# A change to a kernel

A Trainium2 kernel in raw Bass. Each change is traced through the code before it is run; then its result is given, and at the end why.

## The inputs

From the reference program:

~~~python
kernel_name = 'mk_seq_postln_d1_jaxref_r8_f9c096'
~~~

The reference program's inputs, by name, type and shape:

~~~text
L0_attn_x: float32 [4, 512, 512]
L0_attn_A_log: float32 [512, 16]
L0_attn_D: float32 [512]
L0_attn_x_proj_w: float32 [48, 512]
L0_attn_dt_proj_w: float32 [512, 16]
L0_attn_dt_proj_b: float32 [512]
L0_ffn_gate_wq: int32 [1792, 512]
L0_ffn_gate_scale: float32 [1792]
L0_ffn_up_wq: int32 [1792, 512]
L0_ffn_up_scale: float32 [1792]
L0_ffn_down_wq: int32 [512, 1792]
L0_ffn_down_scale: float32 [512]
~~~

## The kernel

This version passes the check below.

~~~python
import concourse.bass as bass
from concourse import mybir
from contextlib import ExitStack
P = 128
BATCH, SEQ, D = 4, 512, 512
TC, KC = SEQ // P, D // P
NS, RK = 16, 16
XR = RK + 2 * NS
INTER = 1792
OT = INTER // P
SLOTS = NS
EPS = 1e-5
X_UP = 2048.0
W_MAX = 128.0
H_BOUND = (1.02 * D * W_MAX) ** 2
H_TOP = 60000.0
fp32, fp16, i32 = mybir.dt.float32, mybir.dt.float16, mybir.dt.int32
ALU = mybir.AluOpType
ACT = mybir.ActivationFunctionType
AXX = mybir.AxisListType.X
ds = bass.ds
def build(nc, x_d, xc_d, A_log, Dw, xproj, dtw, dt_b, wg, gs, wu, us, wd, dscale, identity, out):
    ctx = ExitStack()
    with ctx:
        def sb(name, shape, dt=fp32):
            return ctx.enter_context(nc.sbuf_tensor(name, shape, dt))
        def sem(name):
            return ctx.enter_context(nc.semaphore(name))
        ident = sb("ident", [P, P])
        A = sb("A", [P, KC, NS])
        D1 = sb("D1", [P, D])
        ds_bc = sb("ds_bc", [P, D])
        xw = sb("xw", [P, KC, XR])
        dtw_sb = sb("dtw_sb", [RK + 1, D])
        gs_sb = sb("gs_sb", [P, OT])
        us_sb = sb("us_sb", [P, OT])
        small = sb("small", [P, 5])
        gu = sb("gu", [P, OT])
        neg_half = sb("neg_half", [P, TC])
        wg16 = sb("wg16", [P, KC, INTER], fp16)
        wu16 = sb("wu16", [P, KC, INTER], fp16)
        wd16 = sb("wd16", [P, OT, D], fp16)
        x_tok = sb("x_tok", [P, TC, D])
        x_chan = sb("x_chan", [P, KC, SEQ])
        dt_chan = sb("dt_chan", [P, KC, SEQ])
        u_chan = sb("u_chan", [P, KC, SEQ])
        C_next = sb("C_next", [P, TC, NS])
        C_cur = sb("C_cur", [P, TC, NS])
        acc = sb("acc", [P, TC, D])
        x2 = sb("x2", [P, TC, D])
        ybuf = sb("ybuf", [P, TC, D])
        st = sb("st", [P, TC, 6])
        mv = sb("mv", [P, TC, 2])
        rstd = sb("rstd", [P, TC])
        st2 = sb("st2", [P, 6])
        mv2 = sb("mv2", [P, 2])
        ve2 = sb("ve2", [P, TC])
        nm2 = sb("nm2", [P, TC])
        rstd2 = sb("rstd2", [P, TC])
        nmr2 = sb("nmr2", [P, TC])
        Bb = sb("Bb", [P, 4, SEQ])
        dBx = sb("dBx", [P, 2, KC, SEQ])
        dA = sb("dA", [P, 2, KC, SEQ])
        h = sb("h", [P, 2, KC, SEQ])
        xh = sb("xh", [P, KC, SEQ], fp16)
        xl = sb("xl", [P, KC, SEQ], fp16)
        sh = sb("sh", [P, 4, SEQ])
        hp = sb("hp", [P, 2, OT, SEQ], fp16)
        stage = hp[:].rearrange("p a b c -> p (a b c)").bitcast(i32)
        dt_next = sh
        xh32 = xh[:].rearrange("p a b -> p (a b)").bitcast(fp32).rearrange("p (a b) -> p a b", a=2)
        xl32 = xl[:].rearrange("p a b -> p (a b)").bitcast(fp32).rearrange("p (a b) -> p a b", a=2)
        e_sp, t_sp = [xh32[:, 0, :], xl32[:, 0, :]], [xh32[:, 1, :], xl32[:, 1, :]]
        dtin = ybuf[0:RK + 1, 3, :]
        xp = ybuf[0:XR, 2, :]
        H = [ctx.enter_context(nc.psum_tensor(f"psH{i}", [P, D], fp32)) for i in range(2)]
        F = ctx.enter_context(nc.psum_tensor("psF", [P, 4, 512], fp32))
        G = [ctx.enter_context(nc.psum_tensor(f"psG{i}", [P, 512], fp32)) for i in range(2)]
        B_dram = nc.dram_tensor("B_rows", (2, NS, SEQ), fp32, kind="Internal").ap()
        def sems(*names):
            return [sem(n) for n in names]
        const_in, scale_in, x_in, xc_in, al_in, out_done, b_out = sems(
            "const_in", "scale_in", "x_in", "xc_in", "al_in", "out_done", "b_out")
        b_in = sems("b_in0", "b_in1", "b_in2", "b_in3")
        A_exp, A_set, D1_set, nh_set, zero_set = sems("A_exp", "A_set", "D1_set", "nh_set", "zero_set")
        c_gu, c_sq, c_max, c_par, c_all, c_pow, c_set, c_inv, scales_set = sems(
            "c_gu", "c_sq", "c_max", "c_par", "c_all", "c_pow", "c_set", "c_inv", "scales_set")
        went_on = sem("went_on")
        w_conv = sem("w_conv")
        dBx_ready, scan_done = sems("dBx_ready", "scan_done")
        dA_ready, H_done, acc_done = sems("dA_ready", "H_done", "acc_done")
        xp_ps, ones_set, xp_set, c_ps, cn_set, dt_cur, u_set, C_set, xd_set = sems(
            "xp_ps", "ones_set", "xp_set", "c_ps", "cn_set", "dt_cur", "u_set", "C_set", "xd_set")
        z_ps, z_abs, e_set, w1_set, r_set, ln_set, l_set, dt_set = sems(
            "z_ps", "z_abs", "e_set", "w1_set", "r_set", "ln_set", "l_set", "dt_set")
        ln1_st, ln1_mv, ln1_ve, ln1_rstd, x2_set, x2T_ps, xh_set, xl_set = sems(
            "ln1_st", "ln1_mv", "ln1_ve", "ln1_rstd", "x2_set", "x2T_ps", "xh_set", "xl_set")
        gate_ps, up_ps, silu_set, h_set, hh_set, hl_set = sems(
            "gate_ps", "up_ps", "silu_set", "h_set", "hh_set", "hl_set")
        down_ps, ds_done, y_set, ln2_st, ln2_mv, ln2_ve, ln2_rstd, ln2_nmr, out_set = sems(
            "down_ps", "ds_done", "y_set", "ln2_st", "ln2_mv", "ln2_ve", "ln2_rstd", "ln2_nmr", "out_set")
        block = ctx.enter_context(nc.Block())
        def wait(eng, s, value):
            if not isinstance(value, int) or value > 0:
                eng.wait_ge(s, value)
        def apart(eng):
            eng.sem_inc(went_on, 1)
        def w_chunks():
            for k in range(KC):
                yield wg[k * P:(k + 1) * P, :], wg16[:, k, :]
                yield wu[k * P:(k + 1) * P, :], wu16[:, k, :]
            for t0 in range(0, OT, 3):
                n = min(3, OT - t0)
                yield (wd.rearrange("(t p) d -> p t d", p=P)[:, t0:t0 + n, :],
                       wd16[:, t0:t0 + n, :])
        CH = list(w_chunks())
        CHW = INTER
        NST = OT * SEQ // CHW
        stage_in = [sem(f"stage_in{i}") for i in range(NST)]
        def place(i, dst):
            if len(dst.shape) == 2:
                return stage[:, (i % NST) * CHW:(i % NST) * CHW + INTER]
            n = dst.shape[1]
            return stage[:, (i % NST) * CHW:(i % NST) * CHW + n * D].rearrange("p (t d) -> p t d", d=D)
        DOWN_BY = (11, 13, 14, 15)
        DONE_BY = (13, 14, 15)
        def is_first(r):
            return isinstance(r, int) and r == 0
        @block.sync
        def _(sp):
            for k in range(KC):
                sp.dma_start(x_chan[:, k, :], xc_d[0, k * P:(k + 1) * P, :]).then_inc(xc_in, 16)
                if k == 0:
                    sp.dma_start(xw[:], xproj.rearrange("(k p) r -> p k r", p=P)).then_inc(const_in, 16)
            sp.dma_start(dtw_sb[0:RK, :], dtw).then_inc(const_in, 16)
            sp.dma_start(dtw_sb[RK:RK + 1, :], dt_b).then_inc(const_in, 16)
            sp.dma_start(ident[:], identity).then_inc(const_in, 16)
            sp.dma_start(A[:], A_log.rearrange("(k p) n -> p k n", p=P)).then_inc(al_in, 16)
            sp.dma_start(x_tok[:], x_d[0].rearrange("(c p) d -> p c d", p=P)).then_inc(x_in, 16)
            sp.dma_start(D1[:], Dw.to_broadcast([P, D])).then_inc(scale_in, 16)
            sp.dma_start(ds_bc[:], dscale.to_broadcast([P, D])).then_inc(scale_in, 16)
            sp.dma_start(gs_sb[:], gs).then_inc(scale_in, 16)
            sp.dma_start(us_sb[:], us).then_inc(scale_in, 16)
            def load_weights(i):
                if i < len(CH):
                    wait(sp, w_conv, i - NST + 1)
                    sp.dma_start(place(i, CH[i][1]), CH[i][0]).then_inc(stage_in[i % NST], 16)
            def rows_out(b, parity):
                sp.wait_ge(xp_set, b + 1)
                sp.dma_start(B_dram[parity], xp[RK + NS:XR, :]).then_inc(b_out, 16)
            def b_slot(r, s, parity, lane):
                wait(sp, dBx_ready, 16 * r + s - 3)
                sp.dma_start(Bb[:, lane, :], B_dram[parity, ds(s, 1), :].to_broadcast([P, SEQ])).then_inc(b_in[lane], 16)
            def four_slots(r, parity, first, weights=None):
                for n in range(4):
                    b_slot(r, first + n, parity, n)
                    if weights is not None:
                        load_weights(weights + n)
            rows_out(0, 0)
            sp.wait_ge(b_out, 16)
            for s in range(0, NS, 4):
                four_slots(0, 0, s, weights=s)
                if s == 8:
                    rows_out(1, 1)
            for r in range(1, BATCH):
                sp.wait_ge(b_out, 16 * (r + 1))
                with sp.Fori(0, 3) as i:
                    four_slots(r, r % 2, i * 4)
                if r + 1 < BATCH:
                    rows_out(r + 1, (r + 1) % 2)
                four_slots(r, r % 2, 12)
            sp.wait_ge(b_out, 16 * BATCH)
        @block.tensor
        def _(pe):
            def h_to_tok(r, s, par, c):
                if c == 0:
                    pe.wait_ge(scan_done, 16 * r + s)
                wait(pe, acc_done, 64 * r + 4 * s - 5 + c)
                for k in range(KC):
                    last = nc.tensor.transpose(H[c % 2][:, k * P:(k + 1) * P], h[:, 1 - par, k, c * P:(c + 1) * P], ident[:])
                last.then_inc(H_done, 1)
            def slot(r, s, par, work=(), before=True):
                for j in range(4):
                    if before:
                        h_to_tok(r, s, par, j)
                    if j < len(work):
                        work[j]()
            def product(w16, bank, t, done):
                for k in range(KC):
                    for i, part in enumerate((xh, xl)):
                        last = nc.tensor.matmul(F[:, bank, :], w16[:, k, ds(t * P, P)], part[:, k, :],
                                                start=(k == 0 and i == 0), stop=(k == KC - 1 and i == 1))
                last.then_inc(done, 1)
            def gate(r, t, q, first=False):
                if first:
                    pe.wait_ge(xh_set, 4 * r)
                    pe.wait_ge(xl_set, 4 * r)
                else:
                    pe.wait_ge(silu_set, OT * (r - 1) + t - 1)
                product(wg16, q, t, gate_ps)
            def up(r, t, q, first=False):
                if not first:
                    pe.wait_ge(h_set, OT * (r - 1) + t - 1)
                product(wu16, 2 + q, t, up_ps)
            def tiles(r, t):
                return [lambda: gate(r, t, 0), lambda: gate(r, t + 1, 1), lambda: up(r, t, 0), lambda: up(r, t + 1, 1)]
            def project_x(b):
                pe.wait_ge(xc_in, 64 * (b + 1))
                if is_first(b):
                    pe.wait_ge(const_in, 64)
                else:
                    pe.wait_ge(dt_set, 4 * b)
                for k in range(KC):
                    last = nc.tensor.matmul(G[0][0:XR, :], xw[:, k, :], x_chan[:, k, :], start=(k == 0), stop=(k == KC - 1))
                last.then_inc(xp_ps, 1)
            def c_to_tok(b):
                pe.wait_ge(xp_set, b + 1)
                apart(pe)
                for c in range(TC):
                    last = nc.tensor.transpose(G[1][:, c * 2 * NS:(c + 1) * 2 * NS], xp[0:2 * NS, c * P:(c + 1) * P],
                                               ident[0:2 * NS, 0:2 * NS])
                last.then_inc(c_ps, 1)
            def dt_raw(b, k):
                if k == 1:
                    pe.wait_ge(cn_set, b + 1)
                if k > 1:
                    pe.wait_ge(dt_set, 4 * b + k - 1)
                nc.tensor.matmul(G[k % 2][:], dtw_sb[:, k * P:(k + 1) * P], dtin, start=True, stop=True).then_inc(z_ps, 1)
            def x2_to_chan(r):
                pe.wait_ge(x2_set, 4 * r)
                for k in range(KC):
                    for c in range(TC):
                        last = nc.tensor.transpose(F[:, k, c * P:(c + 1) * P], x2[:, c, k * P:(k + 1) * P], ident[:])
                    last.then_inc(x2T_ps, 1)
            def down(r, first, after):
                for n in range(first, min(after, 4 * 2 * OT)):
                    c, i = n // (2 * OT), n % (2 * OT)
                    t, part = i % OT, i // OT
                    if n == 0:
                        pe.wait_ge(silu_set, OT * r)
                        pe.wait_ge(hh_set, OT * r - 2)
                    if n == OT - 2:
                        pe.wait_ge(hh_set, OT * r)
                    if n == OT:
                        pe.wait_ge(hl_set, OT * r)
                    if n == 4 * OT:
                        pe.wait_ge(h_set, OT * r)
                    last = nc.tensor.matmul(F[:, c, :], hp[:, part, t, c * P:(c + 1) * P], wd16[:, t, :],
                                            start=(i == 0), stop=(i == 27))
                    if i == 27:
                        last.then_inc(down_ps, 1)
            def round_(r, scans=True, ffn=True, setup=True):
                slot(r, 0, 0, before=ffn)
                if ffn:
                    if setup:
                        project_x(r + 1)
                    if scans:
                        h_to_tok(r, 1, 1, 0)
                        h_to_tok(r, 1, 1, 1)
                    x2_to_chan(r)
                    pe.wait_ge(w_conv, len(CH))
                    gate(r, 0, 0, first=True)
                    if scans:
                        h_to_tok(r, 1, 1, 2)
                    gate(r, 1, 1, first=True)
                    if scans:
                        h_to_tok(r, 1, 1, 3)
                    up(r, 0, 0, first=True)
                    if setup:
                        c_to_tok(r + 1)
                        dt_raw(r + 1, 0)
                    up(r, 1, 1, first=True)
                    if setup:
                        dt_raw(r + 1, 1)
                else:
                    slot(r, 1, 1)
                with pe.Fori(0, 2) as i:
                    work = tiles(r, 6 * i + 2) + tiles(r, 6 * i + 4) + tiles(r, 6 * i + 6) if ffn else []
                    for n in range(4):
                        slot(r, 4 * i + (2 + n), n % 2, work[3 * n:3 * n + 3], before=scans)
                if setup and not ffn:
                    project_x(r + 1)
                    c_to_tok(r + 1)
                    dt_raw(r + 1, 0)
                    dt_raw(r + 1, 1)
                for s in range(10, NS):
                    work = [lambda a=5 * (4 * (s - 10) + j): down(r, a, a + 5) for j in range(4)] if ffn else []
                    if setup and s in (12, 13):
                        dt_raw_2 = lambda k=s - 10: dt_raw(r + 1, k)
                        work = [lambda w=work: (w[0]() if w else None, dt_raw_2())] + work[1:]
                    slot(r, s, s % 2, work, before=scans)
            project_x(0)
            c_to_tok(0)
            for k in range(KC):
                dt_raw(0, k)
            round_(0, ffn=False)
            with pe.Fori(1, BATCH - 1) as r:
                round_(r)
            round_(BATCH - 1, setup=False)
            round_(BATCH, scans=False, setup=False)
        @block.scalar
        def _(act):
            def exps(r, s, par):
                wait(act, scan_done, 16 * r + s - 1)
                for j in range(KC):
                    nc.scalar.activation(dA[:, par, j, 1:SEQ], dt_chan[:, j, 1:SEQ], ACT.Exp,
                                         scale=A[:, j, ds(s, 1)]).then_inc(dA_ready, 1)
            def take_dt(r):
                act.wait_ge(dt_set, 4 * r + 4)
                wait(act, dA_ready, 64 * r)
                nc.scalar.copy(dt_chan[:], dt_next[:]).then_inc(dt_cur, 1)
                act.wait_ge(dt_cur, r + 1)
            def take_xp(b):
                act.wait_ge(xp_ps, b + 1)
                if not is_first(b):
                    act.wait_ge(z_ps, 4 * b)
                    act.wait_ge(b_out, 16 * b)
                if not isinstance(b, int) or b > 2:
                    act.wait_ge(out_done, 64 * (b - 2))
                nc.scalar.activation(dtin, dtw_sb[:], ACT.Copy, bias=1.0, scale=0.0).then_inc(ones_set, 1)
                act.wait_ge(ones_set, b + 1)
                nc.scalar.copy(dtin[0:RK, :], G[0][0:RK, :])
                nc.scalar.copy(xp, G[0][0:XR, :]).then_inc(xp_set, 1)
            def take_c(b):
                act.wait_ge(c_ps, b + 1)
                wait(act, C_set, b)
                nc.scalar.copy(C_next[:], G[1][:, 0:TC * 2 * NS].rearrange("p (c n) -> p c n", c=TC)[:, :, RK:RK + NS]
                               ).then_inc(cn_set, 1)
            def softplus_exp(b, k, r=0):
                n = 4 * b + k + 1
                act.wait_ge(z_ps, n)
                wait(act, dt_set, n - 2)
                if k == 0 and not is_first(r):
                    act.wait_ge(gate_ps, OT * r)
                    act.wait_ge(up_ps, OT * r)
                nc.scalar.activation(e_sp[k % 2], G[k % 2][:], ACT.Abs).then_inc(z_abs, 1)
                act.wait_ge(z_abs, n)
                nc.scalar.activation(e_sp[k % 2], e_sp[k % 2], ACT.Exp, scale=-1.0).then_inc(e_set, 1)
            def softplus_ln(b, k):
                act.wait_ge(r_set, 4 * b + k + 1)
                nc.scalar.activation(e_sp[k % 2], e_sp[k % 2], ACT.Ln, bias=1.0).then_inc(ln_set, 1)
            def high_x(r):
                for k in range(KC):
                    act.wait_ge(x2T_ps, 4 * (r - 1) + k + 1)
                    nc.scalar.activation(xh[:, k, :], F[:, k, :], ACT.Copy, scale=X_UP).then_inc(xh_set, 1)
            def tiles(r, t, first=False, setup=False):
                for q in range(2):
                    act.wait_ge(gate_ps, OT * (r - 1) + t + (q + 1))
                    if not first:
                        act.wait_ge(h_set, OT * (r - 1) + t + (q - 1))
                    nc.scalar.activation(sh[:, q, :], F[:, q, :], ACT.Silu, scale=gs_sb[:, ds(t + q, 1)]).then_inc(silu_set, 1)
                if setup:
                    take_c(r + 1)
                for q in range(2):
                    act.wait_ge(h_set, OT * (r - 1) + t + (q + 1))
                    nc.scalar.copy(hp[:, 0, ds(t + q, 1), :].rearrange("p a t -> p (a t)"), sh[:, 2 + q, :]).then_inc(hh_set, 1)
            def norm2(r, c):
                n = 4 * (r - 1) + c + 1
                act.wait_ge(ln2_nmr, n)
                nc.scalar.activation(ybuf[:, c, :], ybuf[:, c, :], ACT.Identity, bias=nmr2[:, c:c + 1],
                                     scale=rstd2[:, c:c + 1]).then_inc(out_set, 1)
                act.wait_ge(out_set, n)
                act.dma_start(out[ds((r - 1) * SEQ + c * P, P), :], ybuf[:, c, :]).then_inc(out_done, 16)
            def load_chan(r):
                act.wait_ge(u_set, r + 1)
                for k in range(KC):
                    act.dma_start(x_chan[:, k, :],
                                  xc_d[ds(r + 1, 1), k * P:(k + 1) * P, :].rearrange("a p t -> p (a t)")).then_inc(xc_in, 16)
            def load_tok(r):
                act.wait_ge(acc_done, 64 * r + 4)
                act.dma_start(x_tok[:], x_d[ds(r + 1, 1), :, :].rearrange("a (c p) d -> p (a c) d", p=P)).then_inc(x_in, 16)
            def convert(i):
                if 0 <= i < len(CH):
                    act.wait_ge(stage_in[i % NST], 16 * (i // NST + 1))
                    nc.scalar.copy(CH[i][1], place(i, CH[i][1])).then_inc(w_conv, 1)
            def late_slot(r, s, setup=True):
                if setup and s >= 11 and s <= 14:
                    softplus_ln(r + 1, s - 11)
                if setup and s <= 13:
                    softplus_exp(r + 1, s - 10, r)
            def round_(r, scans=True, ffn=True, setup=True, last3=True):
                if scans:
                    take_dt(r)
                    exps(r, 0, 0)
                    if setup:
                        load_chan(r)
                    exps(r, 1, 1)
                if last3:
                    norm2(r - 1, 3)
                if setup:
                    take_xp(r + 1)
                if ffn:
                    high_x(r)
                if scans:
                    exps(r, 2, 0)
                if setup:
                    load_tok(r)
                if ffn:
                    if scans:
                        act.wait_ge(u_set, r + 1)
                    tiles(r, 0, first=True, setup=setup)
                with act.Fori(0, 2) as i:
                    for n in range(4):
                        if scans:
                            exps(r, 4 * i + (3 + n), (1 + n) % 2)
                        if ffn and n > 0:
                            tiles(r, 6 * i + 2 * n)
                late_slot(r, 10, setup)
                for s in range(11, NS):
                    if scans:
                        exps(r, s, s % 2)
                    late_slot(r, s, setup)
                    if ffn and s in DONE_BY:
                        norm2(r, DONE_BY.index(s))
            def round_0():
                take_dt(0)
                for s in range(NS):
                    exps(0, s, s % 2)
                    convert(s - 1)
                    if s == 2:
                        load_chan(0)
                        load_tok(0)
                    if s == 10:
                        take_xp(1)
                        take_c(1)
                    if s >= 10:
                        late_slot(0, s)
            act.wait_ge(const_in, 64)
            take_xp(0)
            take_c(0)
            for k in range(KC):
                softplus_exp(0, k)
                softplus_ln(0, k)
            act.wait_ge(al_in, 16)
            nc.scalar.activation(A[:], A[:], ACT.Exp).then_inc(A_exp, 1)
            act.wait_ge(A_set, 1)
            act.wait_ge(zero_set, 1)
            round_0()
            act.wait_ge(scales_set, 1)
            round_(1, last3=False)
            with act.Fori(2, BATCH - 1) as r:
                round_(r)
            round_(BATCH - 1, setup=False)
            round_(BATCH, scans=False, setup=False)
            norm2(BATCH, 3)
            act.wait_ge(out_done, 64 * BATCH)
        @block.gpsimd
        def _(pool):
            def b_slot(r, s, par, lane, fourth):
                pool.wait_ge(b_in[lane], 64 * r + 16 * fourth + 16)
                wait(pool, scan_done, 16 * r + s - 1)
                nc.gpsimd.tensor_tensor(dBx[:, par, :, :], u_chan[:],
                                        Bb[:, lane:lane + 1, :].to_broadcast([P, KC, SEQ]), ALU.mult).then_inc(dBx_ready, 1)
            def static_slot(r, s):
                b_slot(r, s, s % 2, s % 4, s // 4)
            def take_row(r):
                pool.wait_ge(dt_set, 4 * r + 4)
                wait(pool, dBx_ready, 16 * r)
                nc.gpsimd.tensor_tensor(u_chan[:], dt_next[:], x_chan[:], ALU.mult).then_inc(u_set, 1)
                pool.wait_ge(u_set, r + 1)
            def rstd1(r):
                pool.wait_ge(ln1_ve, r)
                nc.gpsimd.tensor_tensor(rstd[:], mv[:, :, 1], neg_half[:], ALU.pow).then_inc(ln1_rstd, 1)
            def rstd_2(r, c):
                pool.wait_ge(ln2_ve, 4 * (r - 1) + c + 1)
                nc.gpsimd.tensor_tensor(rstd2[:, c:c + 1], ve2[:, c:c + 1], neg_half[:, 0:1], ALU.pow).then_inc(ln2_rstd, 1)
                pool.wait_ge(ln2_rstd, 4 * (r - 1) + c + 1)
                nc.gpsimd.tensor_tensor(nmr2[:, c:c + 1], nm2[:, c:c + 1], rstd2[:, c:c + 1], ALU.mult).then_inc(ln2_nmr, 1)
            def low_h(r, t):
                for q in range(2):
                    pool.wait_ge(hh_set, OT * (r - 1) + t + (q + 1))
                    nc.gpsimd.tensor_tensor(hp[:, 1, ds(t + q, 1), :].rearrange("p a t -> p (a t)"), sh[:, 2 + q, :],
                                            hp[:, 0, ds(t + q, 1), :].rearrange("p a t -> p (a t)"),
                                            ALU.subtract).then_inc(hl_set, 1)
            def scale_x(r):
                pool.wait_ge(x_in, 16 * r + 16)
                nc.gpsimd.tensor_tensor(x_tok[:], x_tok[:], D1[:].rearrange("p (a d) -> p a d", a=1).to_broadcast([P, TC, D]),
                                        ALU.mult).then_inc(xd_set, 1)
            def round_(r, scans=True, ffn=True, last3=True, setup=True):
                if scans:
                    take_row(r)
                    static_slot(r, 0)
                    static_slot(r, 1)
                if last3:
                    rstd_2(r - 1, 3)
                if ffn:
                    rstd1(r)
                if scans:
                    static_slot(r, 2)
                if ffn:
                    low_h(r, 0)
                with pool.Fori(0, 2) as i:
                    for n in range(4):
                        if scans:
                            b_slot(r, 4 * i + (3 + n), (1 + n) % 2, (3 + n) % 4, i + (3 + n) // 4)
                        if ffn and n > 0:
                            low_h(r, 6 * i + 2 * n)
                for s in range(11, NS):
                    if scans:
                        static_slot(r, s)
                    if setup and s == 11:
                        scale_x(r + 1)
                    if ffn and s in DONE_BY:
                        rstd_2(r, DONE_BY.index(s))
            nc.gpsimd.memset(dA[:], 0.0).then_inc(zero_set, 1)
            nc.gpsimd.memset(neg_half[:], -0.5).then_inc(nh_set, 1)
            pool.wait_ge(nh_set, 1)
            round_(0, ffn=False, last3=False)
            pool.wait_ge(c_par, 1)
            nc.gpsimd.partition_all_reduce(small[:, 1:2], small[:, 0:1], P, bass.bass_isa.ReduceOp.max).then_inc(c_all, 1)
            pool.wait_ge(c_all, 1)
            nc.gpsimd.tensor_tensor(small[:, 2:3], small[:, 1:2], neg_half[:, 0:1], ALU.pow).then_inc(c_pow, 1)
            round_(1, last3=False)
            with pool.Fori(2, BATCH - 1) as r:
                round_(r)
            round_(BATCH - 1, setup=False)
            round_(BATCH, scans=False, setup=False)
            rstd_2(BATCH, 3)
        @block.vector
        def _(dve):
            def scan(r, s, par):
                dve.wait_ge(dBx_ready, 16 * r + s + 1)
                dve.wait_ge(dA_ready, 64 * r + 4 * s + 4)
                wait(dve, H_done, 64 * r + 4 * s - 4)
                nc.vector.tensor_tensor_scan(h[:, par, :, :].rearrange("p k t -> p (k t)"),
                                             dA[:, par, :, :].rearrange("p k t -> p (k t)"),
                                             dBx[:, par, :, :].rearrange("p k t -> p (k t)"), 0.0,
                                             ALU.mult, ALU.add).then_inc(scan_done, 1)
            def add(r, s, c, n):
                dve.wait_ge(H_done, 64 * r + 4 * s - 3 + c)
                wait(dve, acc_done, 64 * r + 4 * s - 7 + c)
                before = x_tok if isinstance(n, int) and n == 0 else acc
                nc.vector.scalar_tensor_tensor(acc[:, c, :], H[c % 2][:], C_cur[:, c, ds(n, 1)], before[:, c, :],
                                               ALU.mult, ALU.add).then_inc(acc_done, 1)
            def slot(r, s, par, scans=True, between=()):
                if scans:
                    scan(r, s, par)
                for c in range(TC):
                    if scans:
                        add(r, s, c, s - 1)
                    if c < len(between) and between[c] is not None:
                        between[c]()
            def ln1_stats(r, c):
                dve.wait_ge(acc_done, 64 * r - 3 + c)
                apart(dve)
                nc.vector.bn_stats(st[:, c, :], acc[:, c, :]).then_inc(ln1_st, 1)
            def ln1_var(r):
                dve.wait_ge(ln1_st, 4 * r)
                apart(dve)
                for c in range(TC):
                    last = nc.vector.bn_aggr(mv[:, c, :], st[:, c, :])
                last.then_inc(ln1_mv, 1)
                dve.wait_ge(ln1_mv, r)
                nc.vector.tensor_scalar(mv[:, :, 1], mv[:, :, 1], EPS, None, ALU.add).then_inc(ln1_ve, 1)
            def ln1(r):
                dve.wait_ge(ln1_rstd, r)
                if not isinstance(r, int) or r > 1:
                    dve.wait_ge(y_set, 4 * r - 4)
                for c in range(TC):
                    nc.vector.tensor_scalar(x2[:, c, :], acc[:, c, :], mv[:, c, 0:1], rstd[:, c:c + 1],
                                            ALU.subtract, ALU.mult).then_inc(x2_set, 1)
            def take_C(r):
                dve.wait_ge(cn_set, r + 1)
                nc.vector.tensor_copy(C_cur[:], C_next[:]).then_inc(C_set, 1)
                dve.wait_ge(C_set, r + 1)
                dve.wait_ge(xd_set, r + 1)
            def softplus_lost(b, k):
                n = 4 * b + k + 1
                dve.wait_ge(e_set, n)
                nc.vector.tensor_scalar(t_sp[k % 2], e_sp[k % 2], 1.0, -1.0, ALU.add, ALU.add).then_inc(w1_set, 1)
                dve.wait_ge(w1_set, n)
                nc.vector.tensor_tensor(t_sp[k % 2], e_sp[k % 2], t_sp[k % 2], ALU.subtract).then_inc(r_set, 1)
            def softplus_sum(b, k):
                n = 4 * b + k + 1
                dve.wait_ge(ln_set, n)
                nc.vector.tensor_tensor(t_sp[k % 2], t_sp[k % 2], e_sp[k % 2], ALU.add).then_inc(l_set, 1)
                dve.wait_ge(l_set, n)
                nc.vector.scalar_tensor_tensor(dt_next[:, k, :], G[k % 2][:], 0.0, t_sp[k % 2], ALU.max, ALU.add
                                               ).then_inc(dt_set, 1)
            def low_x(r):
                for k in range(KC):
                    dve.wait_ge(xh_set, 4 * (r - 1) + k + 1)
                    nc.vector.scalar_tensor_tensor(xl[:, k, :], F[:, k, :], X_UP, xh[:, k, :],
                                                   ALU.mult, ALU.subtract).then_inc(xl_set, 1)
            def tiles(r, t, first=False, qs=range(2)):
                for q in qs:
                    dve.wait_ge(up_ps, OT * (r - 1) + t + (q + 1))
                    dve.wait_ge(silu_set, OT * (r - 1) + t + (q + 1))
                    if not first:
                        dve.wait_ge(hl_set, OT * (r - 1) + t + (q - 1))
                    nc.vector.scalar_tensor_tensor(sh[:, 2 + q, :], F[:, 2 + q, :], us_sb[:, ds(t + q, 1)], sh[:, q, :],
                                                   ALU.mult, ALU.mult).then_inc(h_set, 1)
            def finish(r, c, setup):
                n = 4 * (r - 1) + c + 1
                dve.wait_ge(down_ps, n)
                if not isinstance(r, int):
                    dve.wait_ge(out_done, 64 * r - 64)
                elif r > 1:
                    dve.wait_ge(out_done, 64 * (r - 1))
                if setup and c == 2:
                    dve.wait_ge(b_out, 16 * r + 32)
                    dve.wait_ge(cn_set, r + 2)
                if setup and c == 3:
                    dve.wait_ge(z_ps, 4 * r + 8)
                nc.vector.tensor_tensor(ybuf[:, c, :], F[:, c, :], ds_bc[:], ALU.mult).then_inc(ds_done, 1)
                dve.wait_ge(ds_done, n)
                nc.vector.tensor_tensor(ybuf[:, c, :], ybuf[:, c, :], x2[:, c, :], ALU.add).then_inc(y_set, 1)
                dve.wait_ge(y_set, n)
                apart(dve)
                nc.vector.bn_stats(st2[:], ybuf[:, c, :]).then_inc(ln2_st, 1)
                dve.wait_ge(ln2_st, n)
                apart(dve)
                nc.vector.bn_aggr(mv2[:], st2[:]).then_inc(ln2_mv, 1)
                dve.wait_ge(ln2_mv, n)
                nc.vector.tensor_scalar(nm2[:, c:c + 1], mv2[:, 0:1], -1.0, None, ALU.mult)
                nc.vector.tensor_scalar(ve2[:, c:c + 1], mv2[:, 1:2], EPS, None, ALU.add).then_inc(ln2_ve, 1)
                dve.wait_ge(ln2_ve, n)
            def round_(r, scans=True, ffn=True, setup=True):
                if scans:
                    scan(r, 0, 0)
                if ffn:
                    for c in range(TC):
                        add(r, 0, c, NS - 1)
                        if c > 0:
                            ln1_stats(r, c - 1)
                    ln1_stats(r, TC - 1)
                    ln1_var(r)
                if scans:
                    scan(r, 1, 1)
                    take_C(r)
                if ffn:
                    ln1(r)
                    dve.wait_ge(x2_set, 4 * r)
                if scans:
                    add(r, 1, 0, 0)
                    add(r, 1, 1, 0)
                if ffn:
                    low_x(r)
                if scans:
                    add(r, 1, 2, 0)
                    add(r, 1, 3, 0)
                if ffn:
                    if scans:
                        dve.wait_ge(u_set, r + 1)
                        dve.wait_ge(dt_cur, r + 1)
                    tiles(r, 0, first=True)
                with dve.Fori(0, 2) as i:
                    for n in range(4):
                        halves = [lambda q=q, n=n: tiles(r, 6 * i + 2 * n, qs=(q,)) for q in range(2)] if ffn and n > 0 else []
                        slot(r, 4 * i + (2 + n), n % 2, scans, [None, None] + halves if n == 3 else [None] + halves)
                for s in range(10, NS):
                    between = [None] * 4
                    if setup and s <= 13:
                        between[1] = lambda k=s - 10: softplus_lost(r + 1, k)
                    if setup and 11 <= s <= 14:
                        between[0] = lambda k=s - 11: softplus_sum(r + 1, k)
                    if ffn and s in DOWN_BY:
                        between[3] = lambda c=DOWN_BY.index(s): finish(r, c, setup)
                    slot(r, s, s % 2, scans, between)
            for k in range(KC):
                softplus_lost(0, k)
                softplus_sum(0, k)
            dve.wait_ge(A_exp, 1)
            nc.vector.tensor_scalar(A[:], A[:], -1.0, None, ALU.mult).then_inc(A_set, 1)
            dve.wait_ge(scale_in, 64)
            nc.vector.tensor_scalar(D1[:], D1[:], 1.0, None, ALU.add).then_inc(D1_set, 1)
            dve.wait_ge(D1_set, 1)
            dve.wait_ge(x_in, 16)
            nc.vector.tensor_tensor(x_tok[:], x_tok[:], D1[:].rearrange("p (a d) -> p a d", a=1).to_broadcast([P, TC, D]),
                                    ALU.mult).then_inc(xd_set, 1)
            nc.vector.tensor_tensor(gu[:], gs_sb[:], us_sb[:], ALU.mult).then_inc(c_gu, 1)
            dve.wait_ge(c_gu, 1)
            nc.vector.tensor_tensor(gu[:], gu[:], gu[:], ALU.mult).then_inc(c_sq, 1)
            dve.wait_ge(c_sq, 1)
            nc.vector.reduce_max(small[:, 0:1], gu[:], AXX).then_inc(c_max, 1)
            dve.wait_ge(c_max, 1)
            nc.vector.tensor_scalar(small[:, 0:1], small[:, 0:1], 1e-30, None, ALU.max).then_inc(c_par, 1)
            round_(0, ffn=False)
            dve.wait_ge(c_pow, 1)
            nc.vector.tensor_scalar(small[:, 3:4], small[:, 2:3], H_TOP / H_BOUND, None, ALU.mult).then_inc(c_set, 1)
            dve.wait_ge(c_set, 1)
            nc.vector.reciprocal(small[:, 4:5], small[:, 3:4]).then_inc(c_inv, 1)
            dve.wait_ge(c_inv, 1)
            nc.vector.tensor_scalar(ds_bc[:], ds_bc[:], small[:, 4:5], None, ALU.mult)
            nc.vector.tensor_scalar(us_sb[:], us_sb[:], small[:, 3:4], 1.0 / X_UP, ALU.mult, ALU.mult)
            nc.vector.tensor_scalar(gs_sb[:], gs_sb[:], 1.0 / X_UP, None, ALU.mult).then_inc(scales_set, 1)
            dve.wait_ge(scales_set, 1)
            with dve.Fori(1, BATCH - 1) as r:
                round_(r)
            round_(BATCH - 1, setup=False)
            round_(BATCH, scans=False, setup=False)
def kernel(**inputs):
    import numpy as np
    import concourse.bacc as bacc
    from concourse.bass_utils import run_bass_kernel_spmd
    a = {k.replace("L0_attn_", "").replace("L0_ffn_", ""): np.asarray(val) for k, val in inputs.items()}
    def t_(w):
        return np.ascontiguousarray(w.T)
    arrays = {
        "x": np.ascontiguousarray(a["x"]),
        "x_chan": np.ascontiguousarray(a["x"].transpose(0, 2, 1)),
        "A_log": np.ascontiguousarray(a["A_log"]),
        "Dw": a["D"].reshape(1, -1),
        "xproj": t_(np.concatenate([a["x_proj_w"][:RK], a["x_proj_w"][RK + NS:], a["x_proj_w"][RK:RK + NS]])),
        "dtw": t_(a["dt_proj_w"]),
        "dt_b": a["dt_proj_b"].reshape(1, -1),
        "wg": t_(a["gate_wq"]),
        "gs": t_(a["gate_scale"].reshape(-1, 128)),
        "wu": t_(a["up_wq"]),
        "us": t_(a["up_scale"].reshape(-1, 128)),
        "wd": t_(a["down_wq"]),
        "dscale": a["down_scale"].reshape(1, -1),
        "identity": np.eye(128, dtype=np.float32),
    }
    nc = bacc.Bacc("TRN2", target_bir_lowering=False, num_devices=1)
    args = [nc.dram_tensor(f"in_{n}", v.shape, mybir.dt.from_np(v.dtype), kind="ExternalInput").ap()
            for n, v in arrays.items()]
    out = nc.dram_tensor("out_y", (BATCH * SEQ, D), fp32, kind="ExternalOutput").ap()
    build(nc, *args, out)
    r = run_bass_kernel_spmd(nc, [{f"in_{n}": v for n, v in arrays.items()}], core_ids=[0])
    return r.results[0]["out_y"].reshape(BATCH, SEQ, D)
~~~

## The check

Each version is built for the chip and then run in the instruction-level simulator with its race detector on. The run must end, and the outputs must be finite and agree with the reference within bounds. A version can fail by a data race, a semaphore race, a deadlock, NaN or inf, wrong values, a read of memory that it has not written, or a refusal by the build. The simulator fills memory that was never written with NaN and refuses most reads of bytes that still belong to an earlier tile. The race detector takes semaphore waits and drains, with what follows from them, as order. Queue order serves between TensorE's matmuls and transposes, except in the row-tile case below; on another engine it does not order a compute instruction's write after an earlier compute instruction's read, whatever the distance. It also counts as data races, when nothing orders them, two engines on one PSUM bank and 32-partition quadrant, reads included; two matmuls from different row tiles of one tiling mode into one bank and quadrant; and two Pool instructions in which different Q7 cores both read or both write the same 16 partitions, the cores being counted from each operand's start partition. A wait on an engine's compute instruction covers its earlier compute instructions. Most reads of SBUF or PSUM bytes last written under another tensor's name are refused, padding included.

## Change 1, to the kernel above

~~~diff
--- before.py
+++ after.py
@@ -185,22 +185,22 @@
                         h_to_tok(r, s, par, j)
                     if j < len(work):
                         work[j]()
-            def product(w16, bank, t, done):
+            def product(w16, bank, t, done, x2_of=None):
                 for k in range(KC):
+                    if x2_of is not None:
+                        pe.wait_ge(xh_set, 4 * (x2_of - 1) + k + 1)
+                        pe.wait_ge(xl_set, 4 * (x2_of - 1) + k + 1)
                     for i, part in enumerate((xh, xl)):
                         last = nc.tensor.matmul(F[:, bank, :], w16[:, k, ds(t * P, P)], part[:, k, :],
                                                 start=(k == 0 and i == 0), stop=(k == KC - 1 and i == 1))
                 last.then_inc(done, 1)
             def gate(r, t, q, first=False):
-                if first:
-                    pe.wait_ge(xh_set, 4 * r)
-                    pe.wait_ge(xl_set, 4 * r)
-                else:
+                if not first:
                     pe.wait_ge(silu_set, OT * (r - 1) + t - 1)
-                product(wg16, q, t, gate_ps)
+                product(wg16, q, t, gate_ps, r if first and t == 0 else None)
             def up(r, t, q, first=False):
                 if not first:
-                    pe.wait_ge(h_set, OT * (r - 1) + t - 1)
+                    pe.wait_ge(h_set, OT * (r - 1) + t + 1)
                 product(wu16, 2 + q, t, up_ps)
             def tiles(r, t):
                 return [lambda: gate(r, t, 0), lambda: gate(r, t + 1, 1), lambda: up(r, t, 0), lambda: up(r, t + 1, 1)]
@@ -242,9 +242,9 @@
                     if n == OT - 2:
                         pe.wait_ge(hh_set, OT * r)
                     if n == OT:
-                        pe.wait_ge(hl_set, OT * r)
+                        pe.wait_ge(hl_set, OT * r + 2)
                     if n == 4 * OT:
-                        pe.wait_ge(h_set, OT * r)
+                        pe.wait_ge(h_set, OT * r + 2)
                     last = nc.tensor.matmul(F[:, c, :], hp[:, part, t, c * P:(c + 1) * P], wd16[:, t, :],
                                             start=(i == 0), stop=(i == 27))
                     if i == 27:
@@ -257,6 +257,9 @@
                     if scans:
                         h_to_tok(r, 1, 1, 0)
                         h_to_tok(r, 1, 1, 1)
+                    if setup:
+                        c_to_tok(r + 1)
+                        dt_raw(r + 1, 0)
                     x2_to_chan(r)
                     pe.wait_ge(w_conv, len(CH))
                     gate(r, 0, 0, first=True)
@@ -266,9 +269,6 @@
                     if scans:
                         h_to_tok(r, 1, 1, 3)
                     up(r, 0, 0, first=True)
-                    if setup:
-                        c_to_tok(r + 1)
-                        dt_raw(r + 1, 0)
                     up(r, 1, 1, first=True)
                     if setup:
                         dt_raw(r + 1, 1)
@@ -311,7 +311,6 @@
                 nc.scalar.copy(dt_chan[:], dt_next[:]).then_inc(dt_cur, 1)
                 act.wait_ge(dt_cur, r + 1)
             def take_xp(b):
-                act.wait_ge(xp_ps, b + 1)
                 if not is_first(b):
                     act.wait_ge(z_ps, 4 * b)
                     act.wait_ge(b_out, 16 * b)
@@ -319,6 +318,7 @@
                     act.wait_ge(out_done, 64 * (b - 2))
                 nc.scalar.activation(dtin, dtw_sb[:], ACT.Copy, bias=1.0, scale=0.0).then_inc(ones_set, 1)
                 act.wait_ge(ones_set, b + 1)
+                act.wait_ge(xp_ps, b + 1)
                 nc.scalar.copy(dtin[0:RK, :], G[0][0:RK, :])
                 nc.scalar.copy(xp, G[0][0:XR, :]).then_inc(xp_set, 1)
             def take_c(b):
@@ -343,16 +343,13 @@
                 for k in range(KC):
                     act.wait_ge(x2T_ps, 4 * (r - 1) + k + 1)
                     nc.scalar.activation(xh[:, k, :], F[:, k, :], ACT.Copy, scale=X_UP).then_inc(xh_set, 1)
-            def tiles(r, t, first=False, setup=False):
+            def tiles(r, t):
                 for q in range(2):
                     act.wait_ge(gate_ps, OT * (r - 1) + t + (q + 1))
-                    if not first:
-                        act.wait_ge(h_set, OT * (r - 1) + t + (q - 1))
+                    act.wait_ge(h_set, OT * (r - 1) + t + (q + 1))
                     nc.scalar.activation(sh[:, q, :], F[:, q, :], ACT.Silu, scale=gs_sb[:, ds(t + q, 1)]).then_inc(silu_set, 1)
-                if setup:
-                    take_c(r + 1)
                 for q in range(2):
-                    act.wait_ge(h_set, OT * (r - 1) + t + (q + 1))
+                    act.wait_ge(h_set, OT * (r - 1) + t + (q + 3))
                     nc.scalar.copy(hp[:, 0, ds(t + q, 1), :].rearrange("p a t -> p (a t)"), sh[:, 2 + q, :]).then_inc(hh_set, 1)
             def norm2(r, c):
                 n = 4 * (r - 1) + c + 1
@@ -394,17 +391,20 @@
                 if scans:
                     exps(r, 2, 0)
                 if setup:
-                    load_tok(r)
-                if ffn:
-                    if scans:
-                        act.wait_ge(u_set, r + 1)
-                    tiles(r, 0, first=True, setup=setup)
+                    take_c(r + 1)
+                if ffn and scans:
+                    act.wait_ge(u_set, r + 1)
+                    apart(act)
                 with act.Fori(0, 2) as i:
                     for n in range(4):
                         if scans:
                             exps(r, 4 * i + (3 + n), (1 + n) % 2)
-                        if ffn and n > 0:
+                        if ffn and n < 3:
                             tiles(r, 6 * i + 2 * n)
+                if ffn:
+                    tiles(r, 12)
+                if setup:
+                    load_tok(r)
                 late_slot(r, 10, setup)
                 for s in range(11, NS):
                     if scans:
@@ -498,12 +498,13 @@
                 for s in range(11, NS):
                     if scans:
                         static_slot(r, s)
-                    if setup and s == 11:
+                    if setup and s == 12:
                         scale_x(r + 1)
                     if ffn and s in DONE_BY:
                         rstd_2(r, DONE_BY.index(s))
             nc.gpsimd.memset(dA[:], 0.0).then_inc(zero_set, 1)
             nc.gpsimd.memset(neg_half[:], -0.5).then_inc(nh_set, 1)
+            pool.sem_inc(hl_set, 2)
             pool.wait_ge(nh_set, 1)
             round_(0, ffn=False, last3=False)
             pool.wait_ge(c_par, 1)
@@ -582,12 +583,11 @@
                     dve.wait_ge(xh_set, 4 * (r - 1) + k + 1)
                     nc.vector.scalar_tensor_tensor(xl[:, k, :], F[:, k, :], X_UP, xh[:, k, :],
                                                    ALU.mult, ALU.subtract).then_inc(xl_set, 1)
-            def tiles(r, t, first=False, qs=range(2)):
+            def tiles(r, t, qs=range(2)):
                 for q in qs:
                     dve.wait_ge(up_ps, OT * (r - 1) + t + (q + 1))
                     dve.wait_ge(silu_set, OT * (r - 1) + t + (q + 1))
-                    if not first:
-                        dve.wait_ge(hl_set, OT * (r - 1) + t + (q - 1))
+                    dve.wait_ge(hl_set, OT * (r - 1) + t + (q + 1))
                     nc.vector.scalar_tensor_tensor(sh[:, 2 + q, :], F[:, 2 + q, :], us_sb[:, ds(t + q, 1)], sh[:, q, :],
                                                    ALU.mult, ALU.mult).then_inc(h_set, 1)
             def finish(r, c, setup):
@@ -625,31 +625,32 @@
                             ln1_stats(r, c - 1)
                     ln1_stats(r, TC - 1)
                     ln1_var(r)
-                if scans:
-                    scan(r, 1, 1)
-                    take_C(r)
                 if ffn:
                     ln1(r)
                     dve.wait_ge(x2_set, 4 * r)
                 if scans:
+                    take_C(r)
                     add(r, 1, 0, 0)
                     add(r, 1, 1, 0)
                 if ffn:
                     low_x(r)
                 if scans:
+                    scan(r, 1, 1)
                     add(r, 1, 2, 0)
                     add(r, 1, 3, 0)
                 if ffn:
                     if scans:
                         dve.wait_ge(u_set, r + 1)
                         dve.wait_ge(dt_cur, r + 1)
-                    tiles(r, 0, first=True)
+                        apart(dve)
                 with dve.Fori(0, 2) as i:
                     for n in range(4):
-                        halves = [lambda q=q, n=n: tiles(r, 6 * i + 2 * n, qs=(q,)) for q in range(2)] if ffn and n > 0 else []
-                        slot(r, 4 * i + (2 + n), n % 2, scans, [None, None] + halves if n == 3 else [None] + halves)
+                        halves = [lambda q=q, n=n: tiles(r, 6 * i + 2 * n, qs=(q,)) for q in range(2)] if ffn and n < 3 else []
+                        slot(r, 4 * i + (2 + n), n % 2, scans, [None] + halves)
                 for s in range(10, NS):
                     between = [None] * 4
+                    if ffn and s == 10:
+                        between = [lambda: tiles(r, 12, qs=(0,)), None, lambda: tiles(r, 12, qs=(1,)), None]
                     if setup and s <= 13:
                         between[1] = lambda k=s - 10: softplus_lost(r + 1, k)
                     if setup and 11 <= s <= 14:
@@ -657,6 +658,7 @@
                     if ffn and s in DOWN_BY:
                         between[3] = lambda c=DOWN_BY.index(s): finish(r, c, setup)
                     slot(r, s, s % 2, scans, between)
+            dve.sem_inc(h_set, 2)
             for k in range(KC):
                 softplus_lost(0, k)
                 softplus_sum(0, k)
~~~

### Trace

1. The diff, in order.
- PE `product`/`gate`: tile 0 of a round waits on `xh_set`/`xl_set` chunk by chunk; F bank 0.
- PE `up`: `h_set` threshold rises by 2. PE `down`: `hl_set` and `h_set` thresholds rise by 2.
- PE `round_`: `c_to_tok(r+1)` and `dt_raw(r+1, 0)` move before `x2_to_chan`; banks G[1], G[0].
- ACT `take_xp`: the `xp_ps` wait moves below the write of ones to `dtin`.
- ACT `tiles`: `first`/`setup` go, and thresholds on `h_set` rise by 2.
- ACT `round_`: `take_c` moves out of `tiles` and stands before the loop, tiles run at n = 0, 1, 2, `tiles(r, 12)` follows the loop, then `load_tok`.
- Pool: `scale_x` moves from s = 11 to 12; `pool.sem_inc(hl_set, 2)`.
- DVE `tiles`: `hl_set` threshold rises by 2, with no first case.
- DVE `round_`: `scan(r, 1, 1)` moves after `low_x`, tiles sit in slots 2, 3, 4, 6, 7, 8 and 10; `dve.sem_inc(h_set, 2)`.

2. Do the offsets agree? `h_set` starts at 2 and only DVE increments it; `hl_set` starts at 2 and only Pool increments it. Round 1, tile 0: ACT's Silu waits `h_set >= 1`, met by the 2. Its hh copy waits for 3, so h of tile 0 is needed. DVE's tile 0 waits `hl_set >= 1`; tile 2 waits for 3, meaning low_h of tile 0, so sh[:, 2] is free by then. PE's `up(1, 2, 0)` waits 14·0 + 2 + 1 = 3, h of tile 0, which read F bank 2. `down` waits 16, all 14 tiles. The offsets are consistent, and each semaphore keeps a single incrementing engine.

3. Does per-chunk waiting let gate 0 overwrite F data still unread? Gate tile 0 writes bank 0 only. Its first matmul follows `xh_set` and `xl_set` for k = 0, whose readers used `F[:, 0, :]`. Gate 1 writes bank 1 after gate 0's waits for k = 3. This closes.

4. Does moving `c_to_tok` disturb G or stop PE? It waits `xp_set >= r+2`, from `take_xp(r+1)`, which on ACT precedes `high_x(r)`. G[1]'s previous users were row r's softplus; `project_x(r+1)` waited `dt_set >= 4(r+1)`. `dt_raw(r+1, 0)` overwrites G[0] after `xp_set`, which covers both copies out of G[0]. No cycle arises.

5. Does the ones write in `take_xp` lose a guard? The old readers of `dtin` are the four dt matmuls, covered by `z_ps >= 4*b`; output rows are covered by `out_done` and the preceding `norm2(r-1, 3)`. The copies from G[0] still follow `xp_ps`. Closed.

6. Does the late `scan(r, 1, 1)` stall anyone before it? `low_x` needs `high_x`, which needs `x2T_ps`. PE reaches `x2_to_chan` after `h_to_tok(r, 1, 1, 0..1)`, needing `scan_done >= 16r+1`. ACT's `exps(r, 2, 0)` needs the same value, and Pool's `static_slot(r, 2)` too. None needs scan 1. `take_C` follows `ln1_stats`, whose last wait `acc_done >= 64r` covers the old reads of `C_cur`; acc is rewritten after `x2_set >= 4r`. Closed.

7. First loop trip, r = 1, slot 2. PE runs transposes c = 0, gate 2 (`silu_set` 1), c = 1, gate 3 (`silu_set` 2), c = 2, up 2 (h of tile 0). DVE runs scan 2, add 0, add 1, tile 0, add 2, tile 1, add 3. ACT gives Silu 0 and 1 after `exps(r, 3, 1)`, which needs scan 1. Pool's `low_h(r, 0)` comes before `b_slot(r, 3)`, after hh 0 and 1. This runs forward.

8. The rest of the loop. Pool at i = 0, n = 3 issues `b_slot(r, 6)` and then `low_h(r, 6)`; DVE handles tiles 6 and 7 in slot 6, whose dBx is already issued. Slots 7 and 8 take tiles 8 and 10. At i = 1, n = 3 Pool issues `b_slot(r, 10)`, then waits in `low_h(r, 12)`. PE finishes gate 13, up 12 and up 13 in slot 9, needing h of tiles 10 and 11 from slot 8. All advance to slot 10.

9. Slot 10 on DVE, round 1, setup true. The list is set by
`between = [lambda: tiles(r, 12, qs=(0,)), None, lambda: tiles(r, 12, qs=(1,)), None]`
and then `between[1] = lambda k=s - 10: softplus_lost(r + 1, k)`. `slot` calls them in index order, so DVE runs: scan 10, add 0, h of tile 12, add 1, `softplus_lost(2, 0)`, add 2, h of tile 13, add 3. The third item starts with `dve.wait_ge(e_set, n)`, n = 4·2 + 0 + 1 = 9.

10. Who raises `e_set` to 9? Rows 0 and 1 gave 8. The ninth comes from `softplus_exp(2, 0, 1)`, called by `late_slot(r, 10, setup)` on ACT. That call stands after `tiles(r, 12)` and `load_tok(r)`.

11. Can ACT finish `tiles(1, 12)` first? Silu 12 and 13 go: they wait `h_set >= 13` and `14`, and the count is at least 14 after tiles 0 to 11 (2 + 12). The hh copy for q = 0 waits 0 + 12 + 3 = 15, met by h of tile 12. The copy for q = 1 waits 0 + 12 + 4 = 16, which requires h of tile 13. That instruction is behind `softplus_lost(2, 0)` in the DVE stream. So DVE waits for `e_set` 9 while ACT, before producing it, waits for `h_set` 16, now 15.

12. Could another increment break the cycle? `h_set` is raised only by DVE's tiles and the single `sem_inc`; `e_set` only by `softplus_exp`. `wait_ge` holds the engine's own stream, and later DVE instructions do not pass it. The circle does not depend on timing. Pool also stops in `low_h(1, 12)` at hh 13, and PE stops once acc_done stays still.

13. Remaining places. `scale_x` at s = 12 needs `load_tok(r)`, which follows `tiles(r, 12)`; without the circle, static slot 12 would come first and it would be met. Round 0 has no ffn, so its slot 10 lacks the tile items and runs. The last rounds have setup false, but they are not reached. No operand or buffer is new, so the build has no evident objection.

14. Weighing: no unordered access appeared in the moved code up to slot 10 of round 1. There DVE and ACT wait on each other on every schedule. The forecast is a hang in the first round with the feed-forward, between `e_set` and `h_set`.

Verdict before the run: it deadlocks (chance of passing: 3 in 100).

### Result

The version deadlocked.

~~~text
DeadlockException: Deadlock detected!
simulate(): machine quiescent with 12 timeline(s) still parked — deadlock:
  Core 0: DVE waits for ACT, ACT waits for DVE.
  The program has branches, so an instruction said to be still to come may never run.
  Core 0: DVE is stuck at I-6164 (TensorScalarPtr, kernel.py:571): e_set (Sem143) is 8 and must be >= 9. ACT I-3471 (Activation, kernel.py:338) would add 1, but comes 6 instructions after I-3462, where ACT is stuck; 7 more instructions would add to it.
  Core 0: ACT is stuck at I-3462 (TensorCopy, kernel.py:353): h_set (Sem160) is 15 and must be >= 16. DVE I-5848 (TensorScalarPtr, kernel.py:591) adds 1 on each pass of its loop, and DVE is stuck in that loop at I-6164; 23 more instructions would add to it.
  Core 0: PE is stuck at I-1350 (Matmult, kernel.py:248): hh_set (Sem161) is 13 and must be >= 14. ACT I-3462 (TensorCopy, kernel.py:353) would add 1, but ACT is stuck at it; 24 more instructions would add to it.
  Core 0: PL is stuck at I-7424 (FusedRegOps, just 
~~~

## Trying a fix

Step 11 found it: DVE's `e_set` 8 of 9 is `softplus_lost(2, 0)`, ACT's `h_set` 15 of 16 the copy for tile 13. PE's `hh_set` 13 of 14 follows; Pool's line is cut. Tile 13 must precede `softplus_lost`; joining both tiles leaves its place alone.

~~~diff
--- before.py
+++ after.py
@@ -651,5 +651,5 @@
                     between = [None] * 4
                     if ffn and s == 10:
-                        between = [lambda: tiles(r, 12, qs=(0,)), None, lambda: tiles(r, 12, qs=(1,)), None]
+                        between = [lambda: tiles(r, 12), None, None, None]
                     if setup and s <= 13:
                         between[1] = lambda k=s - 10: softplus_lost(r + 1, k)
~~~

Tiles 12 and 13 now raise `h_set` to 16 before DVE waits for `e_set`, so ACT can finish its copies and reach `softplus_exp`. Tile 13's inputs are ready: `up_ps` precedes the last transposes of slot 9, its Silu needs only `h_set` 14, and `low_h(r, 10)` precedes `b_slot(r, 10)`. No count changes. The remaining risk is a race hidden in later rounds, which the hang kept from being reached; the recounted waits make that unlikely. Chance of passing: 88 in 100.

The patched version passed the check.

The pass confirms that the circle at slot 10 is gone and that no other failure met the check; the patched version was not run on a chip. It cures the fault, and gives up the spread of tiles 12 and 13 over slot 10's adds. "Its Silu needs only `h_set` 14" is incomplete: it also waits for `gate_ps`. Moving ACT's `late_slot(r, 10, setup)` before `tiles(r, 12)` would also break the circle, untested.

## Why change 1 failed

The message shows the deciding rule at work: an engine held at `wait_ge` does not reach its later increments. In the first kernel tiles 12 and 13 lay inside the loop, before slot 10's `softplus_lost`, so their h never stood behind that wait. A chip would hang too: the Trainium skill's page on hangs names unsatisfiable semaphore waits as a cause.

The trace in hindsight. Steps 9 to 11 decided it, and their counts match the message.

Step 9: "The third item starts with `dve.wait_ge(e_set, n)`" is false; that is `softplus_lost` at index 1, the second entry of `between`, and the third is tile 13.

Step 12: "PE stops once acc_done stays still" is false. By slot 10's second add `acc_done` is 102, and the transpose for c = 2 needs 64 + 40 − 5 + 2 = 101. PE goes on into `down` and stops at its `hh_set` wait, as the message says.

The pass of the patched version settles that the circle was the only failure met by the check.

To carry over. When pieces of work are interleaved in an engine's stream, list each engine's waits and increments in stream order, and check that no wait precedes an increment which its own producer needs first, directly or through other engines.
